# A change to a kernel

A Trainium2 kernel in raw Bass. Each change is traced through the code before it is run; then its result is given, and at the end why.

## The inputs

From the reference program:

~~~python
kernel_name = 'mk_macaron_d1_jaxref_r8_1a96ea'
~~~

The reference program's inputs, by name, type and shape:

~~~text
L0_attn_x: float32 [2, 1024, 128]
L0_attn_W_dkv: float32 [128, 32]
L0_attn_W_uk: float32 [32, 512]
L0_attn_W_uv: float32 [32, 512]
L0_attn_W_dq: float32 [128, 64]
L0_attn_W_uq: float32 [64, 512]
L0_attn_W_qr: float32 [64, 256]
L0_attn_W_kr: float32 [128, 32]
L0_attn_W_out: float32 [512, 128]
L0_attn_idx_wq: float32 [128, 256]
L0_attn_idx_wk: float32 [128, 64]
L0_attn_idx_w: float32 [4]
L0_attn_raw_delta: float32 [16]
L0_ffn_w_qkv: float32 [128, 384]
L0_ffn_w_o: float32 [128, 128]
L0_ffn_g1: float32 [128]
L0_ffn_b1: float32 [128]
L0_ffn_wg: float32 [128, 8]
L0_ffn_w1: float32 [8, 128, 512]
L0_ffn_bb1: float32 [8, 512]
L0_ffn_w2: float32 [8, 512, 128]
L0_ffn_bb2: float32 [8, 128]
L0_ffn_g2: float32 [128]
L0_ffn_b2: float32 [128]
~~~

## The kernel

This version passes the check below. Parts that the changes do not touch are left out, as marked.

~~~python
from contextlib import ExitStack
import numpy as np
import concourse.bass as bass
from concourse import mybir
F32 = mybir.dt.float32
BF16 = mybir.dt.bfloat16
U32 = mybir.dt.uint32
ALU = mybir.AluOpType
ACT = mybir.ActivationFunctionType
AX_X = mybir.AxisListType.X
P = 128
B, L, D = 2, 1024, 128
TOK = B * L
NT = TOK // P
TB = L // P
BANK = 512
NG = TOK // BANK
H, HD = 16, 8
PAIRS = B * H // 2
E, F = 8, 512
# ... lines 21 to 32 stand in the diff
NSEL = KTS - LW
HALF = DR // 2
BT = 16
NB = L // BT
GB = BT // 4
LP = L + P - BT
ROWKV = DC + 2 * DR
# ... lines 40 to 49 stand in the diff
    q, k = np.arange(P)[:, None], np.arange(P)[None, :]
    sel = LW + np.arange(NSEL)[None, :]
    override = sel > q
    g, h, t = (a.reshape(-1, 1) for a in np.meshgrid(np.arange(GB), np.arange(NH), np.arange(4), indexing="ij"))
# ... lines 54 to 84 left out
    at, off = {}, 0
    for n, v in constants().items():
        at[n] = (off, v.shape[1])
        off += v.shape[1]
    return at, off
def build(nc, ins, const_ap, rot_ap, out):
# ... lines 91 to 98 stand in the diff
            return ctx.enter_context(nc.sbuf_tensor(name, shape, dt))
        def sem(name):
            return ctx.enter_context(nc.semaphore(name))
        bank = [ctx.enter_context(nc.psum_tensor(f"bank{i}", [P, BANK], F32)) for i in range(8)]
# ... lines 103 to 106 left out
        ident = cst("ident")
# ... lines 108 to 120 left out
        neghalf = sb("neghalf", [P, NT])
# ... lines 122 to 144 left out
        views = {}
        def view(part, shape, dt=F32, rows=P):
            n = int(np.prod(shape)) * (2 if dt == BF16 else 4) // 4
            off = views.get(part, 0)
            views[part] = off + n
            assert off + n <= ARENA // 4, (part, off + n)
            v = arena[0:rows, off:off + n]
            v = v if dt == F32 else v.bitcast(dt)
            if len(shape) == 1:
                return v
# ... lines 155 to 167 stand in the diff
        maxrest = view("ffn", (2, TB))
        MB = view("ffn", (TB, P), BF16)
# ... lines 170 to 177 stand in the diff
        KL = view("sel", (B, LP), rows=96)
        KVS = view("sel", (NT, ROWKV))
        G = [view("sel", (GB, ROWKV)) for i in range(4)]
        QS = [view("sel", (P,), rows=96) for i in range(2)]
        GTS = [view("sel", (GB, P), rows=ROWKV) for i in range(2)]
        PRD = view("sel", (GB, 2 * DR))
        SM = [view("sel", (2 * P,)) for i in range(2)]
        PB = [view("sel", (2 * P,)) for i in range(2)]
# ... lines 186 to 192 stand in the diff
        best = view("sel", (4, 8))
        bidx = view("sel", (4, 8)).bitcast(U32)
        bidf = view("sel", (2, NSEL))
        views["sel2"] = views["sel"]
        QI = view("sel", (2, TOK))
        KI = view("sel", (TOK,))
# ... lines 199 to 203 left out
        MU, MUS, QT, T1, QRD, QRL = ATTf[:, 0:L], ATTf[:, L:], HNf[:, 0:L], HNf[:, L:], XNf[:, 0:L], XNf[:, L:]
        lg = sb("lg", [P, NT, E])
        pr = sb("pr", [P, NT, E])
        top8 = sb("top8", [P, NT, 8])
        idx8 = sb("idx8", [P, NT, 8], U32)
        idxf = sb("idxf", [P, NT, 2])
# ... lines 210 to 215 stand in the diff
        var_ready, rstd_ready = sem("var_ready"), sem("rstd_ready")
        xn_ready, h_ready = sem("xn_ready"), sem("h_ready")
# ... lines 218 to 227 stand in the diff
        a_done, gelu_done, y_done, acc_done = (sem(n) for n in ("a_done", "gelu_done", "y_done", "acc_done"))
        ew_loaded = [sem(f"ew_loaded{i}") for i in range(2)]
        x_ready = sem("x_ready")
        stored = sem("stored")
        raw_loaded, uqk_turned, uqk_ready, prep_done, prep_ready = (sem(n) for n in ("raw_loaded", "uqk_turned", "uqk_ready", "prep_done", "prep_ready"))
        delta_loaded, sig_ready, ang_ready, trig_ready, rot_sel_ready = (sem(n) for n in ("delta_loaded", "sig_ready", "ang_ready", "trig_ready", "rot_sel_ready"))
        qi_done, qi_ready, ki_done, ki_ready = (sem(n) for n in ("qi_done", "qi_ready", "ki_done", "ki_ready"))
        kv_done, kv_log, kv_ready, kv_stored, kv_padded = (sem(n) for n in ("kv_done", "kv_log", "kv_ready", "kv_stored", "kv_padded"))
        si_done, relu_done, sc_used, best_ready, i_turned, idx_ready = (sem(n) for n in ("si_done", "relu_done", "sc_used", "best_ready", "i_turned", "idx_ready"))
        rot_loaded, rot_ready, cq_done, cq_ready = (sem(n) for n in ("rot_loaded", "rot_ready", "cq_done", "cq_ready"))
        kt_done, kt_log, kt_mu, kt_c, kl_ready = (sem(n) for n in ("kt_done", "kt_log", "kt_mu", "kt_c", "kl_ready"))
        qt_done, qt_ready, mu_done, mu_log, mu_ready, qr_ready = (sem(n) for n in ("qt_done", "qt_ready", "mu_done", "mu_log", "mu_ready", "qr_ready"))
        q_placed = sem("q_placed")
        vw_loaded = [sem(f"vw_loaded{i}") for i in range(4)]
        gathered = [sem(f"gathered{i}") for i in range(4)]
        staged = sem("staged")
        qs_ready, rot_done, gt_done, gts_ready, s_done, sm_ready = (sem(n) for n in ("qs_ready", "rot_done", "gt_done", "gts_ready", "s_done", "sm_ready"))
# ... lines 245 to 259 stand in the diff
        def sp_expert(sp, c, e, buf):
            if not isinstance(e, int) or c or e >= 2:
                sp.wait_ge(y_done, Y0 + NG * E * c + NG * (e - 1))
            w1e = w1_d[e] if isinstance(e, int) else w1_d[bass.ds(e, 1)].rearrange("a d f -> (a d) f")
            w2e = w2_d[e] if isinstance(e, int) else w2_d[bass.ds(e, 1)].rearrange("a p c d -> p (a c) d")
            sp.dma_start(W1[buf], w1e).then_inc(ew_loaded[buf], 16)
            sp.dma_start(W2[buf], w2e).then_inc(ew_loaded[buf], 16)
        def sp_ffn(sp, c):
            if c:
# ... lines 269 to 290 stand in the diff
        def sp_sel(sp):
            sp.wait_ge(x_ready, 1)
            for dst, src in ((RAW[0:DCQ, 0:NH * DH], attn["W_uq"]), (RAW[0:DC, NH * DH:2 * NH * DH], attn["W_uk"]),
                             (RAW[0:DC, 2 * NH * DH:3 * NH * DH], attn["W_uv"])):
                sp.dma_start(dst, src).then_inc(raw_loaded, 16)
            sp.wait_ge(kv_ready, 4)
            for b in range(B):
                base = b * LP
                sp.dma_start(kv_rows[base + LW:base + LW + L].rearrange("(t p) n -> p t n", p=P),
                             KVS[:, b * TB:(b + 1) * TB, :]).then_inc(kv_stored, 16)
                sp.dma_start(kv_rows[base:base + LW], KVS[0:LW, b * TB, :]).then_inc(kv_stored, 16)
                tail = LP - LW - L
                sp.dma_start(kv_rows[base + LW + L:base + LP], KVS[0:tail, b * TB, :]).then_inc(kv_stored, 16)
# ... lines 304 to 306 left out
            for n in range(2 * B):
                g, b = n // B, n % B
                for src, row, ready in ((QT, 0, qt_ready), (QRD, DC, qr_ready), (QRL, DC + DR, qr_ready)):
                    sp.wait_ge(ready, 2 * (n + 1))
                    for h in range(4):
                        sp.dma_start(QALL[row:row + DC, 4 * g + h, b * L:(b + 1) * L], src[h * DC:(h + 1) * DC, :]).then_inc(q_placed, 16)
            sp.wait_ge(kv_stored, 16 * 3 * B)
            with sp.Fori(0, B) as b:
                with sp.Fori(0, NB // 4) as i:
                    for k in range(4):
                        sp.wait_ge(ob_done, C0 + b * NB + i * 4 + k - 3)
                        sp.dma_start(VW[k], kv_rows[bass.ds(b * LP + i * (4 * BT) + k * BT, P), 0:DC]).then_inc(vw_loaded[k], 16)
        def pool_rstd(pool, n):
            pool.wait_ge(var_ready, n + 1)
            pool.tensor_tensor(rstd[:, :], vareps[:, :], neghalf[:, :], ALU.pow).then_inc(rstd_ready, 1)
        def pool_fill(pool, c):
            pool.memset(VA[:, :, :, :, HD:STRIP], 0.0)
# ... lines 324 to 388 stand in the diff
                r = (2 * s + hf) * STRIP
# ... lines 390 to 418 stand in the diff
            for n in range(8):
                if n % 2 == 0:
                    pe.wait_ge(xt_ready, NG * n_turn + n // 2 + 1)
# ... lines 422 to 425 left out
            for g in range(NG):
                for t in range(4):
                    m = pe.matmul(bank[g][:, t * P:(t + 1) * P], XT[:, (4 * g + t) * P:(4 * g + t + 1) * P],
                                  w_qkv[:, 2 * D:3 * D], start=True, stop=True)
# ... lines 430 to 445 stand in the diff
                    m = pe.transpose(bank[gq][:, t * P:(t + 1) * P], ATT[:, 4 * gq + t, :], ident)
                m.then_inc(turned, 1)
            for gq in range(NG):
# ... lines 449 to 463 left out
            for gq in range(NG):
                pe.wait_ge(wt_ready, NG * c + gq + 1)
                for t in range(4):
                    m = pe.matmul(bank[4 + gq][:, t * P:(t + 1) * P], WT[:, (4 * gq + t) * P:(4 * gq + t + 1) * P],
                                  bb2[:, :], start=True, stop=True)
                m.then_inc(b2_done, 1)
            pe.wait_ge(acc0_ready, NG * (c + 1))
# ... lines 471 to 476 stand in the diff
                if tb < NG:
                    for f in range(FC):
                        n = E * NG * FC * c + e * (NG * FC) + tb * FC + f
                        pe.wait_ge(gelu_done, GELU0 + n - 3)
                        pe.matmul(bank[f][:, :], W1[buf][:, f * P:(f + 1) * P], XT[:, tb * BANK:(tb + 1) * BANK],
                                  start=True, stop=True).then_inc(a_done, 1)
                if tb >= 1:
                    u = E * NG * c + e * NG + tb - 1
                    pe.wait_ge(gelu_done, GELU0 + (u + 1) * FC)
                    pe.wait_ge(acc_done, ACC0 + u - 1)
# ... lines 487 to 492 left out
        def pe_sel(pe):
# ... lines 494 to 528 left out
            for tile in range(NT):
                b, w = tile // TB, (tile % TB) * P + LW
                for h in range(NIH):
# ... lines 532 to 535 left out
                    for half in range((w + BANK - 1) // BANK):
                        lo, hi = half * BANK, min(w, (half + 1) * BANK)
# ... lines 538 to 544 left out
            pe.wait_ge(idx_ready, 4 * NT)
# ... lines 546 to 551 left out
            for n in range(2 * B):
                g, b = n // B, n % B
                for half in range(2):
# ... lines 555 to 558 left out
                    for sw in range(2):
                        if n >= 1:
                            pe.wait_ge(mu_ready, 4 * (n - 1) + 2 * half + sw + 1)
                        pe.matmul(bank[2 + 2 * half + sw][:, :], WQR[:, sw, g * P:(g + 1) * P], CQ[:, blk], start=True, stop=True)\
                          .then_inc(mu_done, 1)
            pe.wait_ge(mu_ready, 4 * 2 * B)
            pe.wait_ge(qt_ready, 2 * 2 * B)
            run_blocks(pe, pe_ahead, pe_block)
            pe.wait_ge(oa_ready, C0 + B * NB)
# ... lines 568 to 574 left out
        def pe_index(pe, tile):
            pe.wait_ge(best_ready, tile + 1)
            if tile >= 1:
                pe.wait_ge(idx_ready, 4 * tile)
            pe.transpose(bank[6][0:NSEL, 0:P], bidf[:, tile % 2, :], ident).then_inc(i_turned, 1)
# ... lines 580 to 593 left out
        def pe_local(pe, b, n, k):
            pe.wait_ge(qs_ready, n + 1)
            pe.wait_ge(sm_ready, C0 + n - 1)
            keys = KL.rearrange("p b t -> p (b t)")
            pe.matmul(bank[k % 2][:, 0:P], QS[k % 2], keys[:, bass.ds(n * BT + b * (LP - L), P)], start=True, stop=True)
        def pe_gt(pe, n, k):
            pe.wait_ge(rot_done, n + 1)
            pe.wait_ge(gts_ready, C0 + n - 1)
# ... lines 602 to 604 left out
        def pe_sel_scores(pe, n, k):
            pe.wait_ge(gts_ready, C0 + n + 1)
# ... lines 607 to 610 left out
        def pe_block(pe, b, n, k, early, ahead):
# ... lines 612 to 616 left out
            pe.wait_ge(pts_ready, C0 + n - 1)
# ... lines 618 to 623 left out
            pe.wait_ge(oa_ready, C0 + n - 1)
            pe.wait_ge(pts_ready, C0 + n + 1)
            o = bank[6 + k % 2]
            pe.matmul(o[0:DC, 0:P], VW[k], PTS[k % 2][:, 0:P], start=True, stop=True)
            for g in range(GB):
                m = pe.matmul(o[0:DC, g * STRIP:(g + 1) * STRIP], G[k][:, g, 0:DC], PTS[k % 2][:, P + g * STRIP:P + (g + 1) * STRIP],
                              start=False, stop=True, skip_group_check=True)
            m.then_inc(ob_done, 1)
        def visit16(n, k):
            return n * 4 + (16 - 4 * k)
        def act_turn(act, n):
# ... lines 635 to 660 stand in the diff
            for n in range(9):
                if n < 8:
                    act.wait_ge(qk_done, 8 * c + n + 1)
                    blk = slice((n // 2) * BANK, (n // 2 + 1) * BANK)
                    act.activation((qparts, kparts)[n % 2][:, 0, blk], bank[4 + n % 4][:, :], ACT.Copy).then_inc(p1_done, 1)
                if n >= 1:
# ... lines 667 to 669 left out
                    act.activation((qparts, kparts)[m % 2][:, 1, blk], rest[:, m % 2, :], ACT.Copy).then_inc(p2_done, 1)
            for g in range(NG):
                act.wait_ge(v_done, NG * c + g + 1)
                b, t0 = 4 * g // TB, 4 * g % TB
                for t in range(4):
# ... lines 675 to 688 stand in the diff
            act.activation(lg[:, :, :], lg[:, :, :], ACT.Exp).then_inc(eg_ready, 1)
            for gq in range(NG):
                act.wait_ge(w8_turned, NG * c + gq + 1)
                act.activation(WT[:, gq * BANK:(gq + 1) * BANK], bank[gq][0:E, :], ACT.Copy).then_inc(wt_ready, 1)
# ... lines 693 to 699 left out
        def act_expert(act, c, e, buf):
            act.activation(bias1[buf][:, :], bb1[:, :, :].rearrange("p e f -> p (e f)")[:, bass.ds(e * FC, FC)], ACT.Copy)
            act.drain()
            for tb in range(NG):
                u = E * NG * c + e * NG + tb
                act.wait_ge(y_done, Y0 + u - 1)
                for f in range(FC):
                    act.wait_ge(a_done, u * FC + f + 1)
                    act.activation(H1[tb % 2][:, f, :], bank[f][:, :], ACT.Gelu_apprx_tanh,
                                   bias=bias1[buf][:, f:f + 1]).then_inc(gelu_done, 1)
        def act_log(act, dst, src, done):
# ... lines 711 to 714 left out
            act.activation(dst, dst, ACT.Ln, bias=1.0).then_inc(done, 1)
        def act_sel(act):
            act_turn(act, 3)
            act.wait_ge(uqk_turned, 1)
            act.activation(UQT[:, :, :].rearrange("p a b -> p (a b)"), bank[4][:, 0:NH // 2 * DCQ], ACT.Copy).then_inc(uqk_ready, 1)
            act.activation(UKT[:, :, :].rearrange("p a b -> p (a b)"), bank[5][:, 0:NH // 2 * DC], ACT.Copy).then_inc(uqk_ready, 1)
            act.activation(UVT[:, :, :].rearrange("p a b -> p (a b)"), bank[5][:, NH // 2 * DC:NH * DC], ACT.Copy).then_inc(uqk_ready, 1)
            act.wait_ge(prep_done, 1)
            for k in range(2):
                act.activation(AQ[:, :].rearrange("p (j s c) -> p s j c", s=2, c=DC)[:, k],
                               bank[6 + k][0:DCQ, 0:NH // 2 * DC].rearrange("p (j c) -> p j c", c=DC), ACT.Copy).then_inc(prep_ready, 1)
            for k in range(2):
                act.activation(MO[:, :, :].rearrange("p (j s) d -> p s j d", s=2)[:, k],
                               bank[4 + k][0:DC, :].rearrange("p (j d) -> p j d", d=D), ACT.Copy).then_inc(prep_ready, 1)
            for n in range(8):
                act.wait_ge(qi_done, n + 1)
                act.activation(QI[:, n % 2, (n // 2) * BANK:(n // 2 + 1) * BANK], bank[n][:, :], ACT.Copy).then_inc(qi_ready, 1)
            for q in range(4):
                act.wait_ge(kv_done, q + 1)
                src = bank[4 + q][:, :].rearrange("p (t n) -> p t n", n=P)[:, :, 0:2 * DR]
                act_log(act, KVS[:, 4 * q:4 * q + 4, DC:ROWKV], src, kv_log)
            act.wait_ge(delta_loaded, 16 * 9)
            act.activation(delta_row[:, 1, 0:HALF], delta_row[:, 0, 0:HALF], ACT.Exp, scale=-1.0).then_inc(sig_ready, 1)
            act.activation(delta_col[:, 1:2], delta_col[:, 0:1], ACT.Exp, scale=-1.0).then_inc(sig_ready, 1)
# ... lines 739 to 741 left out
            for tile in range(NT):
                w = (tile % TB) * P + LW
                for h in range(NIH):
# ... lines 745 to 748 left out
                    for half in range((w + BANK - 1) // BANK):
                        lo, hi = half * BANK, min(w, (half + 1) * BANK)
# ... lines 751 to 755 left out
            for n in range(4):
                act.wait_ge(cq_done, n + 1)
                act.activation(CQ[:, n * BANK:(n + 1) * BANK], bank[n][0:DCQ, :], ACT.Copy).then_inc(cq_ready, 1)
            for n in range(4):
# ... lines 760 to 762 left out
                act.activation(KL[0:DC, b, LW + t:LW + t + BANK], bank[4 + n][2 * DR:ROWKV, :], ACT.Copy).then_inc(kt_c, 1)
# ... lines 764 to 766 left out
            for n in range(2 * B):
                for half in range(2):
                    act.wait_ge(qt_done, 2 * n + half + 1)
                    if n >= 1 and half == 0:
                        act.wait_ge(q_placed, 16 * 12 * n)
                    act.activation(QT[:, half * BANK:(half + 1) * BANK], bank[half][:, :], ACT.Copy).then_inc(qt_ready, 1)
                    for sw in range(2):
                        act.wait_ge(mu_done, 4 * n + 2 * half + sw + 1)
# ... lines 775 to 777 left out
            act.wait_ge(q_placed, 16 * 12 * 2 * B)
            run_blocks(act, act_ahead, act_block)
        def act_index(act, tile):
            act.wait_ge(i_turned, tile + 1)
            src = bank[6][0:NSEL, 0:P].rearrange("p (g t) -> p t g", t=4)
            for t in range(4):
                act.activation(IDX[t * NSEL:(t + 1) * NSEL, tile * (P // 4):(tile + 1) * (P // 4)], src[:, t, :], ACT.Copy).then_inc(idx_ready, 1)
        def act_ahead(act, b, n, k):
            act_gt(act, n, k)
        def act_gt(act, n, k):
            act.wait_ge(s_done, C0 + n - 1)
            act.wait_ge(gt_done, n + 1)
            act.activation(GTS[k % 2][0:DC + DR].rearrange("p g n -> p (g n)"), bank[2 + k % 2][0:DC + DR, :], ACT.Copy).then_inc(gts_ready, 1)
        def act_block(act, b, n, k, early, ahead):
            act.wait_ge(tp_done, C0 + n - 1)
            act.wait_ge(sm_ready, C0 + n + 1)
            c = col[:, k % 2, :]
            act.activation(PB[k % 2], SM[k % 2], ACT.Exp, scale=SCALE2, bias=c[:, 1:2], accum_out=c[:, 2:3]).then_inc(pb_exp, 1)
            if ahead:
                act_gt(act, n + 1, (k + 1) % 4)
        def dve_norm(dve, src, dst, n, done, per):
# ... lines 799 to 804 left out
            dve.tensor_scalar(vareps[:, :], mv[:, :, 1], FFN_EPS, None, ALU.add).then_inc(var_ready, 1)
            dve.wait_ge(rstd_ready, n + 1)
            for t in range(NT):
# ... lines 808 to 824 stand in the diff
            dve.drain()
# ... lines 826 to 840 stand in the diff
            att = ATT[:, :, :].rearrange("p t d -> p (t d)")[:, b * L:(b + 1) * L].rearrange("p (h t d) -> p h t d", h=2, d=D)
            for s in range(2):
# ... lines 843 to 855 stand in the diff
                dve.drain()
                dve.wait_ge(y_done, Y0 + u + 1)
                for t in range(4):
                    tile = 4 * tb + t
                    m = dve.scalar_tensor_tensor(ACC[:, tile, :], bank[4 + tb % 2][:, t * P:(t + 1) * P],
                                                 W8[:, tile, bass.ds(e, 1)], ACC[:, tile, :], ALU.mult, ALU.add)
# ... lines 862 to 870 left out
        def dve_ffn(dve, c):
            ln = (0, 4)[c]
            dve_norm(dve, X, XN, ln, xn_ready, 4)
            for n in range(9):
                if n < 8:
# ... lines 876 to 880 left out
                    dve.tensor_tensor(rest[:, n % 2, :], bank[4 + n % 4][:, :], (qparts, kparts)[n % 2][:, 0, blk], ALU.subtract)\
                       .then_inc(r1_done, 1)
                if n >= 1:
                    m = n - 1
                    blk = slice((m // 2) * BANK, (m // 2 + 1) * BANK)
# ... lines 886 to 903 stand in the diff
                                  bank[4 + gq][:, :].rearrange("p (t d) -> p t d", d=D), ALU.add)
            dve.drain()
            dve_norm(dve, XN, HN, ln + 1, None, 4)
            affine(dve, HN, 0, h_ready)
            dve.wait_ge(gate_done, c + 1)
            gate = bank[4][:, 0:NT * E].rearrange("p (t e) -> p t e", e=E)
# ... lines 910 to 953 left out
            dve.scalar_tensor_tensor(X[:, :, :], XN[:, :, :], 0.5, X[:, :, :], ALU.mult, ALU.add).then_inc(x_ready, 1)
            dve.drain()
        def dve_sel(dve):
# ... lines 957 to 961 left out
            for q in range(4):
                dve.wait_ge(kv_log, q + 1)
                src = bank[4 + q][:, :].rearrange("p (t n) -> p t n", n=P)
                rows = KVS[:, 4 * q:4 * q + 4, :]
# ... lines 966 to 1086 left out
        def dve_queries(dve, n, k):
            src = QALL[:, :, bass.ds(n * BT, BT)].rearrange("p h (g t) -> p g h t", t=4)
            dve.wait_ge(s_done, C0 + n - 1)
            dve.tensor_scalar(QS[k % 2].rearrange("p (g h t) -> p g h t", g=GB, h=NH), src, 1.0, None, ALU.mult).then_inc(qs_ready, 1)
        def dve_attended(dve, n, k):
            dst = OA[:, :, bass.ds(n * BT, BT)].rearrange("p h (g t) -> p g h t", t=4)
# ... lines 1093 to 1104 left out
        def dve_block(dve, b, n, k, early, ahead):
# ... lines 1106 to 1119 left out
            dve.wait_ge(pb_exp, C0 + n + 1)
# ... lines 1121 to 1123 left out
            dve.wait_ge(ob_done, C0 + n - 1)
            dve.wait_ge(tp_done, C0 + n + 1)
# ... lines 1126 to 1129 left out
        def _(sp):
# ... lines 1131 to 1138 left out
        def _(pool):
            pool.memset(neghalf[:, :], -0.5)
            pool.memset(spare[:, 0:1], 0.0).then_inc(setup_done, 1)
# ... lines 1142 to 1150 left out
        def _(pe):
# ... lines 1152 to 1158 left out
        def _(act):
            act.dma_start(const[:, :], const_ap).then_inc(const_loaded, 16)
            for dst, src in ((w_qkv[:, :], ffn["w_qkv"]), (w_o[:, :], ffn["w_o"]), (wg[:, :], ffn["wg"]),
# ... lines 1162 to 1164 left out
                act.dma_start(dst, src).then_inc(w_loaded, 16)
            act.dma_start(bb1[:, :, :], ffn["bb1"].rearrange("e (f p) -> p e f", p=P), allow_slow_non_contiguous=True).then_inc(w_loaded, 16)
            for dst, src in ((WKV[:, 0:DR], attn["W_kr"]), (WKV[:, DR:DR + HALF], attn["W_kr"][:, HALF:]),
# ... lines 1168 to 1171 left out
                act.dma_start(dst, src).then_inc(sel_w_loaded, 16)
# ... lines 1173 to 1180 left out
            act.activation(spare[:, 1:2], spare[:, 0:1], ACT.Copy).then_inc(exp_done, EXP0)
            act.activation(spare[:, 2:3], spare[:, 0:1], ACT.Copy).then_inc(gelu_done, GELU0)
# ... lines 1183 to 1186 left out
        def _(dve):
            dve.wait_ge(const_loaded, 16)
            dve.wait_ge(w_loaded, 16 * 9)
            dve.wait_ge(setup_done, 1)
            dve.tensor_copy(ident_b[:, :], ident)
            dve.tensor_copy(mask_qk[:, :], cst("mask_qk"))
# ... lines 1193 to 1198 stand in the diff
            dve.memset(spare[:, 9:10], 0.0).then_inc(max_done, MAX0)
            for x in range(8):
                m = (s_done, sm_ready, gts_ready, pb_exp, tp_done, pts_ready, ob_done, oa_ready)[x]
                dve.memset(spare[:, 10 + x:11 + x], 0.0).then_inc(m, C0)
# ... lines 1203 to 1229 left out
~~~

## The check

Each version is built for the chip and then run in the instruction-level simulator with its race detector on. The run must end, and the outputs must be finite and agree with the reference within bounds. A version can fail by a data race, a semaphore race, a deadlock, NaN or inf, wrong values, a read of memory that it has not written, or a refusal by the build. The simulator fills memory that was never written with NaN and refuses most reads of bytes that still belong to an earlier tile.

## Change 1, to the kernel above

~~~diff
--- before.py
+++ after.py
@@ -21,12 +21,12 @@
 FC = F // P
 FFN_EPS = 1e-5
 NEG = -1.0e30
-PARTS_Q = (0, 0, 0, 1, 1, 1, 2, 2, 2)
-PARTS_K = (0, 1, 2, 0, 1, 2, 0, 1, 2)
-NPROD = len(PARTS_Q)
+NPROD = 3 * 3
 STRIP = 32
+ROWS = NPROD * HD
+MAXROW = 96
 MAXROWS = 3
-ROWS = MAXROWS + NPROD * HD
+RING = 4
 NH, DH, DC, DCQ, DR = 8, 64, 32, 64, 32
 NIH = 4
 LW, KTS = 64, 96
@@ -40,10 +40,12 @@
 SCALE2 = float((DH + DR) ** -0.5)
 PT_RING = 8
 S_RING = 3
-PAIR_LOOPS = ((0, TB // 2), (1, TB // 2 - 1))
 UNITS1 = [(s, t, hf) for t in range(TB) for s in range(2) for hf in range(2) if hf * BANK < (t + 1) * P]
 UNITS2 = [(s, kc, hf) for kc in range(TB) for hf in range(2) for s in range(2) if (hf + 1) * BANK > kc * P]
 N1, N2 = len(UNITS1), len(UNITS2)
+MAX_AT = 5
+ROW_LOADS = 16 * (2 * 2 * 3 + 1)
+EARLY = N1 // 2
 ARENA = 136 * 1024
 def constants():
     f = np.float32
@@ -91,8 +93,8 @@
     at, width = const_layout()
     ffn = {n[7:]: a for n, a in ins.items() if n.startswith("L0_ffn_")}
     attn = {n[8:]: a for n, a in ins.items() if n.startswith("L0_attn_")}
-    q_rows = nc.dram_tensor("q_rows", (PAIRS, 2, NPROD * HD, L), BF16, kind="Internal").ap()
-    k_rows = nc.dram_tensor("k_rows", (PAIRS, 2, NPROD * HD, L), BF16, kind="Internal").ap()
+    q_rows = nc.dram_tensor("q_rows", (PAIRS, 2, HD, 3, L), BF16, kind="Internal").ap()
+    k_rows = nc.dram_tensor("k_rows", (PAIRS, 2, HD, 3, L), BF16, kind="Internal").ap()
     kv_rows = nc.dram_tensor("kv_rows", (B * LP, ROWKV), F32, kind="Internal").ap()
     with ExitStack() as ctx:
         def sb(name, shape, dt=F32):
@@ -155,13 +157,17 @@
             names = "abcd"[:len(shape)]
             sizes = {x: m for x, m in zip(names, shape)}
             return v.rearrange(f"p ({' '.join(names)}) -> p {' '.join(names)}", **sizes)
+        views["experts"] = views.get("ffn", 0)
         qparts = view("ffn", (3, TOK), BF16)
         kparts = view("ffn", (3, TOK), BF16)
+        H1 = [view("experts", (FC, BANK)) for i in range(2)]
+        WT = view("experts", (TOK,), rows=E)
+        assert views["experts"] <= views["ffn"]
         rest = view("ffn", (2, BANK))
         VA = view("ffn", (PAIRS, 2, TB, STRIP))
-        QB = [[view("ffn", (L,), BF16) for h in range(2)] for i in range(2)]
-        KB = [[view("ffn", (L,), BF16) for h in range(2)] for i in range(2)]
-        VS = [view("ffn", (2, TB, STRIP)) for i in range(2)]
+        QB = [[view("ffn", (L,), BF16) for h in range(2)] for i in range(RING)]
+        KB = [[view("ffn", (L,), BF16) for h in range(2)] for i in range(RING)]
+        VS = [view("ffn", (2, TB, STRIP)) for i in range(RING)]
         OT = view("ffn", (BANK,))
         PT = [view("ffn", (BANK,)) for i in range(PT_RING)]
         rowmax = view("ffn", (2, 2, TB))
@@ -170,8 +176,6 @@
         rsum = view("ffn", (2, 2, 4))
         W1 = [view("ffn", (F,)) for i in range(2)]
         W2 = [view("ffn", (FC, D)) for i in range(2)]
-        H1 = [view("ffn", (FC, BANK)) for i in range(2)]
-        WT = view("ffn", (TOK,), rows=E)
         QALL = view("sel", (NH, TOK), rows=96)
         OA = QALL[0:DC]
         RAW = QALL.rearrange("p h t -> p (h t)")
@@ -186,7 +190,6 @@
         PTS = [view("sel", (2 * P,)) for i in range(2)]
         VW = [view("sel", (DC,)) for i in range(4)]
         IDX = view("sel", (NT * P // 4,)).bitcast(U32)
-        IB = [view("sel", (GB,)).bitcast(U32) for i in range(4)]
         col = view("sel", (2, 4))
         SC = view("sel", (L,))
         RL = [view("sel", (L,)) for i in range(2)]
@@ -210,6 +213,8 @@
         g16 = sb("g16", [P, 4, NT])
         oh = sb("oh", [P, 2, NT, E])
         W8 = sb("W8", [P, NT, E])
+        IB = [sb(f"IB{i}", [P, P // 4], U32) for i in range(2)]
+        turn = sb("turn", [P, 2, P // BT])
         spare = sb("spare", [P, 20])
         x_loaded, const_loaded, w_loaded, sel_w_loaded = (sem(n) for n in ("x_loaded", "const_loaded", "w_loaded", "sel_w_loaded"))
         setup_done, filled = sem("setup_done"), sem("filled")
@@ -218,10 +223,9 @@
         turned, xt_ready = sem("turned"), sem("xt_ready")
         qk_done, p1_done, r1_done, p2_done, p3_done = (sem(n) for n in ("qk_done", "p1_done", "r1_done", "p2_done", "p3_done"))
         v_done, va_ready = sem("v_done"), sem("va_ready")
-        rows_spilled = sem("rows_spilled")
-        rows_loaded = [sem(f"rows_loaded{i}") for i in range(2)]
-        cleared, s1_done, max_done, mb_ready, mt_done = (sem(n) for n in ("cleared", "s1_done", "max_done", "mb_ready", "mt_done"))
-        maxrow0, maxrow1 = sem("maxrow0"), sem("maxrow1")
+        rows_spilled = [sem(f"rows_spilled{b}") for b in range(B)]
+        rows_loaded = [sem(f"rows_loaded{i}") for i in range(RING)]
+        s1_done, max_done, mb_ready, mt_done, maxrow_ready = (sem(n) for n in ("s1_done", "max_done", "mb_ready", "mt_done", "maxrow_ready"))
         st_done, exp_done, pv_done, ot_ready, o_turned, att_done = (sem(n) for n in ("st_done", "exp_done", "pv_done", "ot_ready", "o_turned", "att_done"))
         o_done, r_done, gate_done, lg_ready, eg_ready, w8_ready = (sem(n) for n in ("o_done", "r_done", "gate_done", "lg_ready", "eg_ready", "w8_ready"))
         w8_turned, wt_ready, b2_done, acc0_ready = (sem(n) for n in ("w8_turned", "wt_ready", "b2_done", "acc0_ready"))
@@ -245,15 +249,19 @@
         pb_exp, pn_ready, tp_done, pts_ready, ob_done, oa_ready = (sem(n) for n in ("pb_exp", "pn_ready", "tp_done", "pts_ready", "ob_done", "oa_ready"))
         mix_done = sem("mix_done")
         C0 = 4
-        EXP0, PV0, ATT0, GELU0, Y0, ACC0, MAX0, OTURN0 = S_RING, 2 * TB, 1, 4, 2, 2, S_RING, 1
+        EXP0, PV0, ATT0, GELU0, Y0, ACC0, MAX0, OTURN0, OT0 = S_RING, 2 * TB, 2, 4, 2, 2, S_RING, 1, 1
         block = ctx.enter_context(nc.Block())
         w1_d, w2_d = ffn["w1"], ffn["w2"].rearrange("e (c p) d -> e p c d", p=P)
-        def sp_rows(sp, g, it, buf):
-            sp.wait_ge(pv_done, PV0 + TB * (g + it - 1))
+        def sp_rows(sp, c, it, buf):
+            g = PAIRS * c
+            if not isinstance(it, int) or c:
+                sp.wait_ge(pv_done, PV0 + TB * (g + it - RING + 1))
             for s in range(2):
-                for dst, src in ((QB, q_rows), (KB, k_rows)):
-                    sp.dma_start(dst[buf][s][MAXROWS:ROWS, :], src[bass.ds(it, 1), s].rearrange("a r t -> (a r) t")
-                                 if not isinstance(it, int) else src[it, s]).then_inc(rows_loaded[buf], 16)
+                for dst, src, axis in ((QB, q_rows, 1), (KB, k_rows, 0)):
+                    rows = src[it:it + 1, s] if isinstance(it, int) else src[bass.ds(it, 1), s]
+                    rows = rows.rearrange("a d r t -> r (a d) t").unsqueeze(axis).broadcast_to([3, 3, HD, L])
+                    for i in range(3):
+                        sp.dma_start(dst[buf][s][i * 3 * HD:(i + 1) * 3 * HD, :], rows[i]).then_inc(rows_loaded[buf], 16)
             va = VA[:, :, :, :, :].rearrange("p a s k d -> p (a s k d)")
             n = 2 * TB * STRIP
             sp.dma_start(VS[buf][:, :, :, :].rearrange("p s k d -> p (s k d)"), va[:, bass.ds(it * n, n)]).then_inc(rows_loaded[buf], 16)
@@ -269,22 +277,20 @@
                 sp.wait_ge(x_ready, 2)
             sp_expert(sp, c, 0, 0)
             sp_expert(sp, c, 1, 1)
-            sp.wait_ge(p3_done, 8 * (c + 1))
-            for src, pick, dst in ((qparts, PARTS_Q, q_rows), (kparts, PARTS_K, k_rows)):
-                for r, part in enumerate(pick):
-                    for b in range(B):
-                        d = dst[b * (PAIRS // B):(b + 1) * (PAIRS // B), :, r * HD:(r + 1) * HD, :]
-                        sp.dma_start(d.rearrange("j s d t -> (j s) d t"), src[:, part, b * L:(b + 1) * L])\
-                          .then_inc(rows_spilled, 16)
-            sp.wait_ge(rows_spilled, 2 * NPROD * B * 16 * (c + 1))
+            for b in range(B):
+                sp.wait_ge(p3_done, 8 * c + 8 // B * (b + 1))
+                for src, dst in ((qparts, q_rows), (kparts, k_rows)):
+                    sp.dma_start(dst[b * (PAIRS // B):(b + 1) * (PAIRS // B)].rearrange("j s d r t -> (j s d) r t"),
+                                 src[:, :, b * L:(b + 1) * L]).then_inc(rows_spilled[b], 16)
+            sp.wait_ge(rows_spilled[0], 2 * 16 * (c + 1))
             sp.wait_ge(va_ready, NG * (c + 1))
             sp.wait_ge(filled, c + 1)
-            g = PAIRS * c
-            sp_rows(sp, g, 0, 0)
-            sp_rows(sp, g, 1, 1)
-            with sp.Fori(1, PAIRS // 2) as i:
-                sp_rows(sp, g, i * 2, 0)
-                sp_rows(sp, g, i * 2 + 1, 1)
+            for k in range(RING):
+                sp_rows(sp, c, k, k)
+            sp.wait_ge(rows_spilled[1], 2 * 16 * (c + 1))
+            with sp.Fori(1, PAIRS // RING) as i:
+                for k in range(RING):
+                    sp_rows(sp, c, i * RING + k, k)
             with sp.Fori(1, E // 2) as i:
                 sp_expert(sp, c, i * 2, 0)
                 sp_expert(sp, c, i * 2 + 1, 1)
@@ -324,65 +330,74 @@
             pool.drain()
             pool.memset(VA[:, :, :, :, HD:HD + 1], 1.0)
             pool.memset(MB[:, :, :], 0.0)
-            for buf in range(2):
+            for buf in range(RING):
                 for s in range(2):
-                    m = pool.memset(KB[buf][s][0:MAXROWS, :], 1.0)
+                    pool.drain()
+                    pool.memset(QB[buf][s][64:MAXROW, :], 0.0)
+                    pool.memset(KB[buf][s][64:MAXROW, :], 0.0)
+                    pool.drain()
+                    pool.memset(KB[buf][s][MAXROW:MAXROW + MAXROWS, :], 1.0)
             pool.drain()
             pool.memset(spare[:, 3:4], float(c)).then_inc(filled, 1)
         def pool_sel(pool):
             pool_rstd(pool, 3)
             pool.wait_ge(kv_stored, 16 * 3 * B)
-            with pool.Fori(0, NT) as i:
-                for k in range(P // BT):
-                    buf = k % 4
-                    pool.wait_ge(ob_done, C0 + i * (P // BT) + k - 3)
-                    if k == 0:
-                        pool.wait_ge(idx_ready, 4 * (i + 1))
-                    pool.tensor_copy(IB[buf], IDX[:, bass.ds(i * (P // 4) + k * GB, GB)]).then_inc(staged, 1)
+            with pool.Fori(0, NT // 2) as i:
+                for half in range(2):
+                    pool.wait_ge(idx_ready, 8 * i + 4 * (half + 1))
+                    pool.tensor_copy(IB[half][:, :], IDX[:, bass.ds((2 * i + half) * (P // 4), P // 4)]).then_inc(staged, 1)
                     pool.drain()
-                    for g in range(GB):
-                        pool.indirect_dma_start(G[buf][:, g, :], None, kv_rows, bass.IndirectOffsetOnAxis(ap=IB[buf][:, g:g + 1], axis=0))\
-                            .then_inc(gathered[buf], 16)
+                    for k in range(P // BT):
+                        pool.wait_ge(ob_done, C0 + i * (2 * P // BT) + half * (P // BT) + k - 3)
+                        pool.tensor_tensor(turn[:, half, k:k + 1], neghalf[:, 0:1], neghalf[:, 0:1], ALU.add)
+                        for g in range(GB):
+                            pool.indirect_dma_start(G[k % 4][:, g, :], None, kv_rows,
+                                                    bass.IndirectOffsetOnAxis(ap=IB[half][:, k * GB + g:k * GB + g + 1], axis=0))\
+                                .then_inc(gathered[k % 4], 16)
         def pe_turn(pe, tile, n, ready, base):
             for g in range(NG):
                 pe.wait_ge(ready, base + g + 1)
                 for t in range(4):
                     m = pe.transpose(bank[g][:, t * P:(t + 1) * P], tile(4 * g + t), ident)
                 m.then_inc(turned, 1)
-        def pe_pass1(pe, g, it, buf, u, visit):
+        def pe_pass1(pe, c, it, buf, u, visit):
             s, qt, hf = UNITS1[u]
+            n = PAIRS * c + it
             if u == 0:
-                pe.wait_ge(rows_loaded[buf], 80 * (g // 2 + visit + 1))
-                pe.wait_ge(cleared, 2 * (g + it + 1))
-            pe.wait_ge(max_done, MAX0 + N1 * (g + it) + u + 1 - S_RING)
+                pe.wait_ge(rows_loaded[buf], ROW_LOADS * (PAIRS // RING * c + visit + 1))
+            pe.wait_ge(max_done, MAX0 + N1 * n + u + 1 - S_RING)
             lo, hi = hf * BANK, min((qt + 1) * P, (hf + 1) * BANK)
             o = bank[u % S_RING]
             m = pe.matmul(o[:, 0:hi - lo], QB[buf][s][0:ROWS, qt * P:(qt + 1) * P], KB[buf][s][0:ROWS, lo:hi], start=True, stop=True)
             if hi == (qt + 1) * P:
                 m = pe.matmul(o[:, hi - lo - P:hi - lo], ident_b[:, :], mask_qk[:, :], start=False, stop=True, skip_group_check=True)
             m.then_inc(s1_done, 1)
-        def pe_maxrows(pe, g, it):
-            pe.wait_ge(mb_ready, g + it + 1)
+        def pe_maxrows(pe, c, it):
+            n = PAIRS * c + it
+            pe.wait_ge(att_done, ATT0 + n - 1)
+            pe.wait_ge(mb_ready, n + 1)
             mt = bank[7][:, :].bitcast(BF16)
             for qt in range(TB):
                 m = pe.transpose(mt[:, qt * P:(qt + 1) * P], MB[:, qt, :], ident_b[:, :])
             m.then_inc(mt_done, 1)
-        def pe_scores(pe, g, it, buf, w):
+        def pe_scores(pe, c, it, buf, w):
             s, kc, hf = UNITS2[w]
-            if w < 2:
-                pe.wait_ge((maxrow0, maxrow1)[s], g + it + 1)
-            pe.wait_ge(exp_done, EXP0 + N2 * (g + it) + w + 1 - S_RING)
+            n = PAIRS * c + it
+            if w == 0:
+                pe.wait_ge(maxrow_ready, 2 * n + 2)
+            pe.wait_ge(exp_done, EXP0 + N2 * n + w + 1 - S_RING)
             lo, hi = max(kc * P, hf * BANK), (hf + 1) * BANK
-            o = bank[S_RING + w % S_RING]
-            m = pe.matmul(o[:, 0:hi - lo], KB[buf][s][0:ROWS, kc * P:(kc + 1) * P], QB[buf][s][0:ROWS, lo:hi], start=True, stop=True)
+            o, rows = bank[S_RING + w % S_RING], MAXROW + MAXROWS
+            m = pe.matmul(o[:, 0:hi - lo], KB[buf][s][0:rows, kc * P:(kc + 1) * P], QB[buf][s][0:rows, lo:hi], start=True, stop=True)
             if lo == kc * P:
                 m = pe.matmul(o[:, 0:P], ident_b[:, :], mask_kq[:, :], start=False, stop=True, skip_group_check=True)
             m.then_inc(st_done, 1)
-        def pe_values(pe, g, it, buf, kc):
+        def pe_values(pe, c, it, buf, kc):
             units = [w for w in range(N2) if UNITS2[w][1] == kc]
+            n = PAIRS * c + it
             if kc == 0:
-                pe.wait_ge(att_done, ATT0 + g + it)
-            pe.wait_ge(exp_done, EXP0 + N2 * (g + it) + units[-1] + 1)
+                pe.wait_ge(ot_ready, OT0 + n)
+            pe.wait_ge(exp_done, EXP0 + N2 * n + units[-1] + 1)
             for w in units:
                 s, _, hf = UNITS2[w]
                 lo = max(kc * P, hf * BANK)
@@ -390,29 +405,34 @@
                 m = pe.matmul(bank[6][r:r + STRIP, lo - hf * BANK:BANK], VS[buf][:, s, kc, :],
                               PT[w % PT_RING][:, 0:(hf + 1) * BANK - lo], start=(kc == 0), stop=True, skip_group_check=True)
             m.then_inc(pv_done, 1)
-        def pe_outputs(pe, g, it):
-            pe.wait_ge(ot_ready, g + it + 1)
+        def pe_outputs(pe, c, it):
+            pe.wait_ge(att_done, ATT0 + PAIRS * c + it)
+            pe.wait_ge(ot_ready, OT0 + PAIRS * c + it + 1)
             for t in range(4):
-                m = pe.transpose(bank[6][:, t * P:(t + 1) * P], OT[:, t * P:(t + 1) * P], ident)
+                m = pe.transpose(bank[7][:, t * P:(t + 1) * P], OT[:, t * P:(t + 1) * P], ident)
             m.then_inc(o_turned, 1)
-        LEAD = 1
-        PER_TILE = 4
-        def pe_step(pe, g, b, it, buf, ahead, visit):
-            u = 0
-            for kc in range(TB + 1):
-                todo = [u + k for k in range(PER_TILE) if u + k < N1] if ahead and kc >= LEAD else []
-                u += len(todo)
+        def ahead_units(left):
+            return [(1, u) for u in range(EARLY, N1) if left >= 1] + [(2, u) for u in range(EARLY) if left >= 2]
+        def pe_step(pe, c, b, it, buf, left, visit):
+            todo = ahead_units(left)
+            def ahead(n):
+                for _ in range(min(n, len(todo))):
+                    a, u = todo.pop(0)
+                    pe_pass1(pe, c, it + a, (buf + a) % RING, u, visit + (buf + a) // RING)
+            for kc in range(1, TB + 1):
                 for w in [w for w in range(N2) if UNITS2[w][1] == kc]:
-                    pe_scores(pe, g, it, buf, w)
-                    if todo:
-                        pe_pass1(pe, g, it + 1, 1 - buf, todo.pop(0), visit + buf)
-                for k in todo:
-                    pe_pass1(pe, g, it + 1, 1 - buf, k, visit + buf)
-                if kc == TB and ahead:
-                    pe_maxrows(pe, g, it + 1)
-                if kc >= 1:
-                    pe_values(pe, g, it, buf, kc - 1)
-            pe_outputs(pe, g, it)
+                    pe_scores(pe, c, it, buf, w)
+                    ahead(1)
+                if kc == MAX_AT and left >= 1:
+                    pe_maxrows(pe, c, it + 1)
+                pe_values(pe, c, it, buf, kc - 1)
+            if left >= 1:
+                pe_first_scores(pe, c, it + 1, (buf + 1) % RING, ahead)
+            pe_outputs(pe, c, it)
+        def pe_first_scores(pe, c, it, buf, ahead):
+            for w in [w for w in range(N2) if UNITS2[w][1] == 0]:
+                pe_scores(pe, c, it, buf, w)
+                ahead(1)
         def pe_ffn(pe, c):
             n_turn = (0, 4)[c]
             pe_turn(pe, lambda t: XN[:, t, :], n_turn, xn_ready, NG * 2 * c)
@@ -430,16 +450,13 @@
                 m.then_inc(v_done, 1)
             pe.wait_ge(va_ready, NG * (c + 1))
             pe.wait_ge(r1_done, 8 * (c + 1))
-            g = PAIRS * c
             for u in range(N1):
-                pe_pass1(pe, g, 0, 0, u, 0)
-            pe_maxrows(pe, g, 0)
-            for b, n in PAIR_LOOPS:
-                with pe.Fori(0, n) as i:
-                    pe_step(pe, g, b, i * 2 + b * TB, 0, True, i + b * TB // 2)
-                    pe_step(pe, g, b, i * 2 + b * TB + 1, 1, True, i + b * TB // 2)
-            pe_step(pe, g, B - 1, PAIRS - 2, 0, True, PAIRS // 2 - 1)
-            pe_step(pe, g, B - 1, PAIRS - 1, 1, False, PAIRS // 2 - 1)
+                pe_pass1(pe, c, 0, 0, u, 0)
+            for u in range(EARLY):
+                pe_pass1(pe, c, 1, 1, u, 0)
+            pe_maxrows(pe, c, 0)
+            pe_first_scores(pe, c, 0, 0, lambda n: None)
+            run_steps(pe, pe_step, c)
             pe.wait_ge(att_done, ATT0 + PAIRS * (c + 1))
             for gq in range(NG):
                 for t in range(4):
@@ -471,6 +488,15 @@
             with pe.Fori(0, E // 2) as i:
                 pe_expert(pe, c, i * 2, 0, i)
                 pe_expert(pe, c, i * 2 + 1, 1, i)
+        def run_steps(eng, step, c):
+            per = PAIRS // B // RING
+            for b in range(B):
+                n = per - (b == B - 1)
+                with eng.Fori(0, n) as i:
+                    for k in range(RING):
+                        step(eng, c, b, i * RING + b * (PAIRS // B) + k, k, PAIRS, i + b * per)
+            for k in range(RING):
+                step(eng, c, B - 1, PAIRS - RING + k, k, RING - 1 - k, B * per - 1)
         def pe_expert(pe, c, e, buf, visit):
             pe.wait_ge(ew_loaded[buf], 32 * (E // 2 * c + 1 + visit))
             for tb in range(NG + 1):
@@ -635,26 +661,34 @@
             for g in range(NG):
                 act.wait_ge(turned, NG * n + g + 1)
                 act.activation(XT[:, g * BANK:(g + 1) * BANK], bank[g][:, :], ACT.Copy).then_inc(xt_ready, 1)
-        def act_exps(act, g, it, w):
-            act.wait_ge(st_done, N2 * (g + it) + w + 1)
-            k = UNITS2[w - PT_RING][1]
-            act.wait_ge(pv_done, PV0 + TB * (g + it) + k + 1 - (TB if w < PT_RING else 0))
-            s, kc, hf = UNITS2[w]
-            n = (hf + 1) * BANK - max(kc * P, hf * BANK)
-            act.activation(PT[w % PT_RING][:, 0:n], bank[S_RING + w % S_RING][:, 0:n], ACT.Exp, scale=float(HD) ** -0.5)\
-               .then_inc(exp_done, 1)
-        def act_maxrow(act, g, it, buf):
-            act.wait_ge(mt_done, g + it + 1)
-            act.activation(QB[buf][1][0:MAXROWS, :], bank[7][:, :].bitcast(BF16)[STRIP:STRIP + MAXROWS, :], ACT.Copy)\
-               .then_inc(maxrow1, 1)
-        def act_step(act, g, b, it, buf, ahead):
+        def act_exps(act, c, it, kcs):
+            n = PAIRS * c + it
             for w in range(N2):
-                act_exps(act, g, it, w)
-            if ahead:
-                act_maxrow(act, g, it + 1, 1 - buf)
-            act.wait_ge(pv_done, PV0 + TB * (g + it + 1))
-            act.wait_ge(o_turned, OTURN0 + g + it)
+                s, kc, hf = UNITS2[w]
+                if kc not in kcs:
+                    continue
+                act.wait_ge(st_done, N2 * n + w + 1)
+                k = UNITS2[w - PT_RING][1]
+                act.wait_ge(pv_done, PV0 + TB * n + k + 1 - (TB if w < PT_RING else 0))
+                m = (hf + 1) * BANK - max(kc * P, hf * BANK)
+                act.activation(PT[w % PT_RING][:, 0:m], bank[S_RING + w % S_RING][:, 0:m], ACT.Exp, scale=float(HD) ** -0.5)\
+                   .then_inc(exp_done, 1)
+        def act_maxrows(act, c, it, buf):
+            act.wait_ge(mt_done, PAIRS * c + it + 1)
+            for s in range(2):
+                act.activation(QB[buf][s][MAXROW:MAXROW + MAXROWS, :],
+                               bank[7][:, :].bitcast(BF16)[s * STRIP:s * STRIP + MAXROWS, :], ACT.Copy).then_inc(maxrow_ready, 1)
+        def act_step(act, c, b, it, buf, left, visit):
+            act_exps(act, c, it, range(1, MAX_AT + 1))
+            if left >= 1:
+                act_maxrows(act, c, it + 1, (buf + 1) % RING)
+            act_exps(act, c, it, range(MAX_AT + 1, TB))
+            n = PAIRS * c + it
+            act.wait_ge(pv_done, PV0 + TB * (n + 1))
+            act.wait_ge(o_turned, OTURN0 + n)
             act.activation(OT[:, :], bank[6][:, :], ACT.Copy).then_inc(ot_ready, 1)
+            if left >= 1:
+                act_exps(act, c, it + 1, (0,))
         def act_ffn(act, c):
             n_turn = (0, 4)[c]
             act_turn(act, n_turn)
@@ -675,14 +709,9 @@
                     dst = VA[:, b * (PAIRS // B):(b + 1) * (PAIRS // B), :, t0 + t, 0:HD].rearrange("p a s d -> p (a s) d")
                     m = act.activation(dst, bank[g][:, t * P:(t + 1) * P].rearrange("p (h d) -> p h d", d=HD), ACT.Copy)
                 m.then_inc(va_ready, 1)
-            g = PAIRS * c
-            act_maxrow(act, g, 0, 0)
-            for b, n in PAIR_LOOPS:
-                with act.Fori(0, n) as i:
-                    act_step(act, g, b, i * 2 + b * TB, 0, True)
-                    act_step(act, g, b, i * 2 + b * TB + 1, 1, True)
-            act_step(act, g, B - 1, PAIRS - 2, 0, True)
-            act_step(act, g, B - 1, PAIRS - 1, 1, False)
+            act_maxrows(act, c, 0, 0)
+            act_exps(act, c, 0, (0,))
+            run_steps(act, act_step, c)
             act_turn(act, n_turn + 1)
             act_turn(act, n_turn + 2)
             act.wait_ge(lg_ready, c + 1)
@@ -808,17 +837,20 @@
                 m = dve.tensor_scalar(dst[:, t, :], src[:, t, :], mv[:, t, 0:1], rstd[:, t:t + 1], ALU.subtract, ALU.mult)
                 if done is not None and t % 4 == 3:
                     m.then_inc(done, 1)
-        def dve_max(dve, g, it, u):
+        def dve_max(dve, c, it, u):
             s, qt, hf = UNITS1[u]
-            dve.wait_ge(s1_done, N1 * (g + it) + u + 1)
+            dve.wait_ge(s1_done, N1 * (PAIRS * c + it) + u + 1)
             n = min((qt + 1) * P - hf * BANK, BANK)
             dve.tensor_reduce(rowmax[:, hf, s, qt:qt + 1], bank[u % S_RING][:, 0:n], AX_X, ALU.max).then_inc(max_done, 1)
-        def dve_maxrows(dve, g, it, buf):
+        def dve_maxrows(dve, c, it):
             parts = [MB[:, :, 0:2 * STRIP].rearrange("p t (s r) -> p s t r", s=2)[:, :, :, r] for r in range(MAXROWS)]
             top = rowmax[:, 0, :, :]
+            n = PAIRS * c + it
             dve.drain()
             dve.tensor_tensor(rowmax[:, 0, :, 4:], rowmax[:, 0, :, 4:], rowmax[:, 1, :, 4:], ALU.max)
             dve.drain()
+            if not isinstance(n, int) or n:
+                dve.wait_ge(mt_done, n)
             dve.tensor_scalar(parts[0], top, -1.0, None, ALU.mult)
             dve.drain()
             dve.scalar_tensor_tensor(maxrest[:, :, :], top, -1.0, parts[0], ALU.mult, ALU.subtract)
@@ -826,15 +858,9 @@
             dve.tensor_copy(parts[1], maxrest[:, :, :])
             dve.drain()
             dve.tensor_tensor(parts[2], maxrest[:, :, :], parts[1], ALU.subtract).then_inc(mb_ready, 1)
-            dve.wait_ge(mt_done, g + it + 1)
-            dve.tensor_copy(QB[buf][0][0:MAXROWS, :], bank[7][:, :].bitcast(BF16)[0:MAXROWS, :]).then_inc(maxrow0, 1)
-        def dve_clear(dve, g, it, buf):
-            dve.wait_ge(pv_done, PV0 + TB * (g + it - 1))
-            for s in range(2):
-                dve.memset(QB[buf][s][0:MAXROWS, :], 0.0).then_inc(cleared, 1)
-        def dve_outputs(dve, g, b, it):
-            dve.wait_ge(o_turned, OTURN0 + g + it + 1)
-            o = bank[6][:, :].rearrange("p (t s h d) -> p s h t d", t=4, s=2, h=2)
+        def dve_outputs(dve, c, b, it):
+            dve.wait_ge(o_turned, OTURN0 + PAIRS * c + it + 1)
+            o = bank[7][:, :].rearrange("p (t s h d) -> p s h t d", t=4, s=2, h=2)
             for s in range(2):
                 dve.reciprocal(rsum[:, s, :, :], o[:, s, :, :, HD])
             dve.drain()
@@ -843,13 +869,13 @@
                 m = dve.tensor_tensor(att[:, :, :, bass.ds((it - b * TB) * (2 * HD) + s * HD, HD)], o[:, s, :, :, 0:HD],
                                       rsum[:, s, :, :].unsqueeze(3).broadcast_to([P, 2, 4, HD]), ALU.mult)
             m.then_inc(att_done, 1)
-        def dve_step(dve, g, b, it, buf, ahead):
-            if ahead:
-                dve_clear(dve, g, it + 1, 1 - buf)
-                for u in range(N1):
-                    dve_max(dve, g, it + 1, u)
-                dve_maxrows(dve, g, it + 1, 1 - buf)
-            dve_outputs(dve, g, b, it)
+        def dve_step(dve, c, b, it, buf, left, visit):
+            todo = ahead_units(left)
+            for a, u in todo:
+                dve_max(dve, c, it + a, u)
+                if (a, u) == (1, N1 - 1):
+                    dve_maxrows(dve, c, it + 1)
+            dve_outputs(dve, c, b, it)
         def dve_expert(dve, c, e):
             for tb in range(NG):
                 u = E * NG * c + e * NG + tb
@@ -886,18 +912,13 @@
                     dve.wait_ge(p2_done, 8 * c + m + 1)
                     p = (qparts, kparts)[m % 2]
                     dve.tensor_tensor(p[:, 2, blk], rest[:, m % 2, :], p[:, 1, blk], ALU.subtract).then_inc(p3_done, 1)
-            g = PAIRS * c
             dve.wait_ge(filled, c + 1)
-            dve_clear(dve, g, 0, 0)
             for u in range(N1):
-                dve_max(dve, g, 0, u)
-            dve_maxrows(dve, g, 0, 0)
-            for b, n in PAIR_LOOPS:
-                with dve.Fori(0, n) as i:
-                    dve_step(dve, g, b, i * 2 + b * TB, 0, True)
-                    dve_step(dve, g, b, i * 2 + b * TB + 1, 1, True)
-            dve_step(dve, g, B - 1, PAIRS - 2, 0, True)
-            dve_step(dve, g, B - 1, PAIRS - 1, 1, False)
+                dve_max(dve, c, 0, u)
+            dve_maxrows(dve, c, 0)
+            for u in range(EARLY):
+                dve_max(dve, c, 1, u)
+            run_steps(dve, dve_step, c)
             for gq in range(NG):
                 dve.wait_ge(o_done, NG * c + gq + 1)
                 dve.tensor_tensor(XN[:, 4 * gq:4 * gq + 4, :], XN[:, 4 * gq:4 * gq + 4, :],
@@ -1193,6 +1214,7 @@
             dve.tensor_copy(mask_kq[:, :], cst("mask_kq")).then_inc(setup_done, 1)
             dve.memset(spare[:, 4:5], 0.0).then_inc(pv_done, PV0)
             dve.memset(spare[:, 5:6], 0.0).then_inc(o_turned, OTURN0)
+            dve.memset(spare[:, 18:19], 0.0).then_inc(ot_ready, OT0)
             dve.memset(spare[:, 6:7], 0.0).then_inc(att_done, ATT0)
             dve.memset(spare[:, 7:8], 0.0).then_inc(y_done, Y0)
             dve.memset(spare[:, 8:9], 0.0).then_inc(acc_done, ACC0)
~~~

### Trace

1. Hunks in order.
- Constants: `ROWS` becomes 72; `MAXROW=96`, `RING=4`, `MAX_AT=5`, `ROW_LOADS=208`, `EARLY=12` (N1=24, N2=24). `PAIR_LOOPS` goes.
- DRAM `q_rows`/`k_rows`: three parts per head instead of nine rows.
- Arena: `H1`, `WT` laid over `qparts`/`kparts`; `QB`, `KB`, `VS` ring of four; `IB` leaves the arena as two [P,32] tensors; new `turn`.
- Semaphores: `rows_spilled` per batch, four `rows_loaded`, one `maxrow_ready`; `cleared`, `maxrow0/1` gone.
- `ATT0` 2, `OT0` 1; `sp_rows`, spill and load loops.
- `pool_fill` zeroes rows 64:96 and sets ones at 96:99; `pool_sel` stages by tile.
- PE, ACT and DVE attention: pass 1 runs up to two pairs ahead, max rows move to 96:99, first scores move to the previous step, output transposes go from bank 6 to bank 7. `run_steps`; one memset for `ot_ready`.

2. Space. Per partition: `qparts`+`kparts` 24576, `rest` 4096, `VA` 32768, `QB` 16384, `KB` 16384, `VS` 8192, `OT` 2048, `PT` 16384, `rowmax`+`maxrest` 192, `MB` 2048, `rsum` 64, `W1` 4096, `W2` 4096: 131328, against 139264. `H1` 16384 plus `WT` 8192 is 24576, so `assert views["experts"] <= views["ffn"]` holds with equality. Outside the arena only 320 bytes are added.

3. Can `WT` or `H1` overwrite `qparts` while it is being spilled? SP waits on both `rows_spilled` semaphores before loading pair 4, PE needs those rows, and ACT writes `WT` only after all its steps, whose waits on `pv_done` come from PE. DVE's last read of `qparts` is covered by `p3_done`. Ordered.

4. Spill: for b=0, `wait_ge(p3_done, 8*c + 4)`. The m order is q0,k0,q1,k1, so four increments cover both 512-blocks of batch 0. Two DMAs give 32, the value `2 * 16 * (c + 1)` waits for. Destination `(j s d) r t` is (128,3,1024) and merges evenly; the source has the same shape. Batch 1 spills to other DRAM rows while pairs 0..3 load.

5. Row loads. `rows` is [3,8,1024]. For Q, `unsqueeze(1)` makes `rows[i]` part i three times: 0,0,0,1,1,1,2,2,2. For K, `unsqueeze(0)` gives parts 0,1,2 on each i. Those are the removed `PARTS_Q`, `PARTS_K`. Destination [24,1024] against source [3,8,1024]: is a shape difference refused? The removed spill paired (16,8,1024) with [128,1024] and built, so a shape difference alone is not refused. The merge `(a d)` has a of size 1, so its stride is immaterial. A source may repeat under the Trainium skill's DMA page. Thirteen DMAs give 208 per visit.

6. Ring reuse. `pv_done >= 16 + 8*(g+it-3)` means pairs up to it-4 have finished, and it-4 owns the same buffer. Trips: it=4 needs pair 0; it=15 needs pair 11. PE's visit: b=0 gives i, b=1 gives 2, the tail 3, equal to it//4; ahead units add `(buf + a) // RING`. At it=7 (k=3, visit 1), a=2 gives buffer 1, visit 2, pair 9: right. No increment of the next visit can fill the earlier wait, since PE has passed that wait by then.

7. Unwritten rows. Scores read 0:99. Rows 0:72 come from DMA, 72:96 from Pool's zeros, KB 96:99 from Pool's ones, QB 96:99 from ACT. The memset of 64:96 overlaps DMA rows 64:72, but SP waits on `filled` first. ACT's operands start at partitions 96 and 0 or 32. PE waits `maxrow_ready >= 2*n+2`, both copies. No hole remains.

8. Pass 1 counts. Scores for kc=1..5 number 4,4,4,2,2 = 16, so `ahead` has issued the twelve units 12..23 of pair it+1 and four of it+2 before `pe_maxrows` at kc=5. kc=6,7 add four, first scores four: 24, all before `pe_outputs`. DVE reduces in that order and only then does `dve_outputs`. With left=1 there are 12 and with left=0 none, on both engines. it=13 has left 2 and reaches pair 15 exactly.

9. Do PE and ACT wait in a circle? ACT in a step: exps kc 1..5, max rows, exps 6,7, `OT`, exps kc 0 of the next pair. Score w needs exp w-3. w=11 needs exp 8, which needs values(0), issued at kc=1. w=15 needs exp 12, needing values(1), issued at kc=2. Exps 18,19 need values(2). First score 3 of it+1 needs exp 0 of it+1, behind ACT's `OT` copy; that needs values(7), issued at kc=8, and `o_turned` of it-1, issued a step ago. Then `pe_outputs` waits `ot_ready`. No cycle. First trip: exp 0 waits `pv_done` at most 16, the initial value.

10. Bank 7. `pe_maxrows(n)` waits `att_done >= 2+n-1`, so outputs of pairs 0..n-2 have been read; the last bank-7 write before it was outputs(n-2). `pe_outputs(it)` follows first scores of it+1, which waited for both ACT copies out of bank 7, and waits `att_done >= 2+it`, outputs through it-1. The first use comes after `r1_done` 8(c+1), so the projections have been read. The Trainium skill's PSUM page makes same bank and quadrant overlap an error; no two engines meet here.

11. Bank 6 and `OT`. `values(0)` of n waits `ot_ready >= 1+n`, i.e. ACT has copied pair n-1; before ACT's first increment only the DVE memset can supply the 1. ACT's `OT` write waits `o_turned >= 1+n`. Closed.

12. DVE buffers. `dve_maxrows(it+1)` has read `rowmax` before units of it+2 write it, with drains between. `MB` writes wait `mt_done >= n`, the earlier transposes. For c=0, it=0 the wait is skipped; at c=1, n=16 is real. DVE no longer writes `QB`, so the removed `cleared` protects nothing.

13. `pool_sel`. `idx_ready` 8i+4(half+1) is 4(tile+1). IB columns k*4+g match the old index. IB[0] is rewritten at i+1 after the wait for half 1, k=7: 16i+12 blocks done, covering tile 2i's blocks 16i..16i+7. IB[1] is rewritten after 16i+20 done, covering 16i+15. G waits at n-3 stand. `turn` reads the constant `neghalf`, and nobody reads `turn`. Could a waiter on `staged` starve, as it counts 16 instead of 128? No printed line waits on it.

14. c=1: `pool_fill`'s caller is left out, so its waits are not judged. q_rows is rewritten only after `x_ready`, past all loads.

15. Weighing. No fault was found. The riskiest new access is bank 7 shared by max rows and outputs; it closes on the `att_done` waits in `pe_maxrows` and `pe_outputs` together with the `maxrow_ready` wait in `pe_scores`. What doubt remains lies in left-out lines and the reshaped broadcast DMA. The forecast is a pass.

Verdict before the run: it passes the check (chance of passing: 83 in 100).

### Result

The version passed the check.

## Why change 1 passed

A near version failed with a data race:

~~~text
RaceCondition: Serialization hazard (Pool instruction with Q7 core 4 writing SBUF partitions 64-79 then Pool instruction with Q7 core 0 writing SBUF partitions 64-79): the earlier instruction is Pool instruction #9 and engine Pool is only synchronized with Pool instructions through #7 when the current instruction issues; two Q7 cores both reading, or both writing, the same 16 SBUF partitions at the same time can corrupt data and hang the Pool engine (seen on trn2 hardware). Make the Pool engine wait for the earlier instruction's completion before it issues the current one.
Earlier instruction:
[cut]
~~~

From that version to this one:

~~~diff
--- before.py
+++ after.py
@@ -333,6 +333,8 @@
             for buf in range(RING):
                 for s in range(2):
+                    pool.drain()
                     pool.memset(QB[buf][s][64:MAXROW, :], 0.0)
                     pool.memset(KB[buf][s][64:MAXROW, :], 0.0)
+                    pool.drain()
                     pool.memset(KB[buf][s][MAXROW:MAXROW + MAXROWS, :], 1.0)
             pool.drain()
@@ -405,4 +407,5 @@
             m.then_inc(pv_done, 1)
         def pe_outputs(pe, c, it):
+            pe.wait_ge(att_done, ATT0 + PAIRS * c + it)
             pe.wait_ge(ot_ready, OT0 + PAIRS * c + it + 1)
             for t in range(4):
~~~

The easiest place to break was `pool_fill`. `pool.memset(MB[:, :, :], 0.0)` starts at partition 0, so core 4 writes partitions 64-79. `pool.memset(QB[buf][s][64:MAXROW, :], 0.0)` starts at 64, and since cores are counted from the operand's start, core 0 writes 64-79.

The buffers differ, but the message's rule concerns partitions: two Q7 cores must not both write the same 16 at once. The GPSIMD page agrees that consecutive Pool instructions are no barrier between cores. The first `pool.drain()` in the inner loop makes Pool finish before the `QB` memset.

The near version lacks that drain and failed with core 4, then core 0, on 64-79. The later instruction is the first `QB` memset, the first one there that starts at 64. The earlier one starts at 0 and follows the last drain: the `MB` memset or the `VA` ones memset just before it. The message's numbers say which: #9 is the second after #7, so it is the `MB` memset, and the new drain waits for both. The same drain also separates `MB`'s core 6 from core 0 of `KB[buf][s][MAXROW:MAXROW + MAXROWS, :]`. The added drain between 64:96 and 96:99 separates no shared partitions; a version with only the first drain is not shown.

In the earlier passing kernel, `KB[buf][s][0:MAXROWS, :]` started at 0, so core 0 followed core 0 on its own partitions. Bank 7 and the ring stay ordered by `att_done`, `maxrow_ready` and `pv_done`. The other added line, the `att_done` wait in `pe_outputs`, is no part of the Pool fault; it matters at the last pair, where no `pe_maxrows` has made the same wait.

The trace in hindsight. The forecast was right. Steps 6, 8, 9 and 10 decided it: ring reuse, matching unit order, no wait cycle, bank 7 ordering. The trace's recounts hold: 208 per visit (step 5), 24 units ahead (step 8), 131328 bytes (step 2). 

Step 7 settled who writes rows 64:99, but never asked which Q7 cores write them, so the risk the near version exposed went unexamined. Step 14 left the caller of `pool_fill` unjudged, and step 15 kept a doubt about the broadcast DMA. The pass settles both for the build and simulator; nothing was run on a chip.

To carry over. When a Pool memset moves to a new start partition, map the Q7 cores of it and of the preceding Pool instructions from their own starts.
